# A change to a kernel

A Trainium2 kernel in raw Bass. Each change is traced through the code before it is run; then its result is given, and at the end why.

## The inputs

The reference program's inputs, by name, type and shape:

~~~text
x: float32 [12500, 64]
src: int32 [212500]
dst: int32 [212500]
edge_attr_64: float32 [212500, 64]
edge_type_8: int32 [212500]
L0_gnn_W1: float32 [64, 128]
L0_gnn_b1: float32 [128]
L0_gnn_gamma: float32 [128]
L0_gnn_bn_beta: float32 [128]
L0_gnn_W2: float32 [128, 64]
L0_gnn_b2: float32 [64]
L0_gnn_scale: float32 [1]
L1_gnn_W: float32 [64, 128]
L1_gnn_b: float32 [64]
L2_gnn_W: float32 [64, 64]
L2_gnn_c: float32 [1]
L3_gnn_conv_weights: float32 [8, 4, 64, 16]
L3_gnn_attn_l: float32 [8, 4, 16]
L3_gnn_attn_r: float32 [8, 4, 16]
L3_gnn_h_bias: float32 [64]
~~~

## The kernel

This version passes the check below. Parts that the changes do not touch are left out, as marked.

~~~python
from contextlib import ExitStack
import concourse.bass as bass
from concourse import mybir
F32 = mybir.dt.float32
BF16 = mybir.dt.bfloat16
I32 = mybir.dt.int32
ALU = mybir.AluOpType
ACT = mybir.ActivationFunctionType
AX = mybir.AxisListType.X
N, E, D, H = 12500, 212500, 64, 128
RELS, HEADS, DH = 8, 4, 16
P = 128
NP, NB = 125, 100
# ... lines 14 to 49 left out
HALF = STEPS * W
REL_HEADS = RELS * HEADS
IDX_PIECES = 4
# ... lines 53 to 56 left out
EPS2 = 1e-15
def build(nc, x, src, dst, edge_attr, edge_type, w0a, b0a, gamma, beta, w0b, b0b, scale0,
          w1, b1, w2, c2, w3, al3, ar3, b3, out):
    with ExitStack() as whole:
# ... lines 61 to 84 left out
        def sb(name, shape, dt, ctx=whole):
            return ctx.enter_context(nc.sbuf_tensor(name, shape, dt))
        def counter(names, ctx):
            return [nc.alloc_semaphore(name=n) for n in names.split()]
# ... lines 89 to 97 left out
        X = sb("X", [NP, NB, D], F32)
        Hn = sb("Hn", [NP, NB, D], F32)
        T = sb("T", [NP, NB, D], F32)
        eps5 = sb("eps5", [NP, 1], F32)
        last_edge = sb("last_edge", [P, NB], I32)
        has_edge = sb("has_edge", [NP, NB], F32)
        inv_deg = sb("inv_deg", [NP, NB], F32)
# ... lines 105 to 115 left out
        def bcs(a, at, width=D):
            return a[:, :, None].broadcast_to([NP, at.stop - at.start, width])
# ... lines 118 to 129 left out
        def load_indices(sp, rows, sems, pieces=range(IDX_PIECES)):
# ... lines 131 to 139 left out
            def step(ins):
                count[0] += 1
                ins.then_inc(sem, 1)
                eng.wait_ge(sem, count[0])
            return step
        def layernorm_std(act, small, eps5, var_ready, std_ready, k=1, at=slice(0, NB)):
            act.wait_ge(var_ready, k)
            nc.scalar.activation(small[:, 1, at], small[:, 1, at], ACT.Sqrt, bias=eps5, scale=1.0 / D).then_inc(std_ready, 1)
        def layernorm_relu(dve, step, small, xin, hout, var_ready, std_ready, k=1, at=slice(0, NB)):
            v = nc.vector
            m, r, xa, ha, ta = small[:, 0, at], small[:, 1, at], xin[:, at, :], hout[:, at, :], T[:, at, :]
            step(v.reduce_sum(m, xa, AX))
            step(v.scalar_tensor_tensor(ha, bcs(m, at), -1.0 / D, xa, ALU.mult, ALU.add))
            step(v.tensor_tensor(ta, ha, ha, ALU.mult))
            step(v.reduce_sum(r, ta, AX))
            dve.sem_inc(var_ready, 1)
            dve.wait_ge(std_ready, k)
            step(v.reciprocal(r, r))
            step(v.scalar_tensor_tensor(ha, ha, 0.0, bcs(r, at), ALU.max, ALU.mult))
# ... lines 159 to 173 left out
        with nc.cleanup_on_exit(), ExitStack() as ctx:
# ... lines 175 to 195 left out
            QB = NB // 4
            LN_ACT = 10
            stats = sb("stats", [NP, 2, QB, 6], F32, ctx)
# ... lines 199 to 393 left out
        def slot_free(eng, sem, c, each=1, ago=2):
# ... lines 395 to 403 left out
        def softmax_edges(layer):
# ... lines 405 to 408 left out
            with nc.cleanup_on_exit(), ExitStack() as ctx:
                def psum(name, shape):
                    return ctx.enter_context(nc.psum_tensor(f"{name}_{layer}", shape, F32))
                def buf(name, shape, dt=F32):
                    return sb(f"{name}_{layer}", shape, dt, ctx)
                def sem(name):
                    return nc.alloc_semaphore(name=f"{name}_{layer}")
# ... lines 416 to 478 left out
                with nc.Block() as block:
# ... lines 480 to 749 left out
                    def _(act):
                        a = nc.scalar
                        def widen(c, b, r):
                            act.wait_ge(got_rows[b], r * ROWS + ROWS)
                            slot_free(act, turned, c)
                            for h, at in ((0, 0), (1, HEADS + 2 * D)):
                                ins = a.activation(
# ... lines 757 to 759 left out
                        def move(c, b, r):
                            act.wait_ge(turned, c + 1)
                            if rel:
                                slot_free(act, bent, c, ago=1)
                                a.activation(score_c[:, :], ps_score[:, c % SCORES, :], ACT.Copy).then_inc(moved, 1)
                            else:
                                a.activation(ps_score[:, c % SCORES, :], ps_score[:, c % SCORES, :], ACT.Relu).then_inc(moved, 1)
# ... lines 767 to 771 left out
                        def copy_out(c, b, r):
                            act.wait_ge(back, c + 1)
                            slot_free(act, put[b], r, each=32, ago=1)
                            for j in range(2):
                                ins = a.activation(out_e[:, b, :, :, j * D:(j + 1) * D],
                                                   ps_out[:, j, :].rearrange("p (k h f) -> p h k f", k=TILES, h=HALVES), ACT.Copy)
                            ins.then_inc(copied, 1)
# ... lines 779 to 785 left out
                        else:
                            def low_hots(c, b, r):
                                slot_free(act, counted, c)
                                for g in range(PARTS):
                                    at = g * PC + c
                                    ins = a.activation(hot_low[:, b % 2, g, :], numbers[:, :], ACT.Square, bias=minus_low[:, at:at + 1])
                                ins.then_inc(parted_low, 1)
                                act.wait_ge(parted_low, c + 1)
                                a.activation(hot_low[:, b % 2, :, :], hot_low[:, b % 2, :, :], ACT.Relu, scale=-1.0, bias=1.0).then_inc(lowed, 1)
                            def node_ends(s):
                                if s == STEPS + 3:
                                    act.wait_ge(flipped, 1)
                                    a.activation(upto_t[:, :], ps_upto, ACT.Copy).then_inc(upto_ready, 1)
# ... lines 799 to 802 left out
        def mean_edges():
            with nc.cleanup_on_exit(), ExitStack() as ctx:
                def buf(name, shape, dt=F32):
                    return sb(f"m_{name}", shape, dt, ctx)
                def psum(name, shape):
                    return ctx.enter_context(nc.psum_tensor(f"m_{name}", shape, F32))
                def sem(name):
                    return nc.alloc_semaphore(name=f"m_{name}")
                MOST = -(-PC // PERIOD)
                same_b = buf("same_b", [P, SLOTS, W], BF16)
                rows = buf("rows", [P, SLOTS, TILES, HALVES * D])
                sums = buf("sums", [P, 2, W])
                out_e = buf("out_e", [P, SLOTS, HALVES, TILES, D])
# ... lines 816 to 821 stand in the diff
                low_i = buf("low_i", [P, PC], I32)
                high_i = buf("high_i", [P, 2, PC], I32)
                minus_low = buf("minus_low", [P, PARTS, PC])
                high_f = buf("high_f", [P, PARTS, PC])
# ... lines 826 to 831 left out
                ps_base = psum("ps_base", [P, W])
                ps_columns = psum("ps_columns", [P, W])
                ps_sort = psum("ps_sort", [P, W])
                got_mask, got_rows, put = ([sem(f"{n}{b}") for b in range(SLOTS)] for n in
# ... lines 836 to 843 stand in the diff
                    return (w * PC) // PERIOD
                def of_turn(w):
                    return range(cum(w), cum(w + 1))
                def unrolled(sort, *stages):
# ... lines 848 to 853 left out
                def buffer_free(eng, g, w):
                    before = g * PC + cum(w - 1) if w else (g - 1) * PC + cum(PERIOD - 1)
                    if before > 0:
                        eng.wait_ge(placed, before)
                with nc.Block() as block:
                    @block.sync
                    def _(sp):
                        def load(c, b, r):
                            slot_free(sp, summed, c, ago=SLOTS)
                            sp.sem_inc(issue, 1)
                            for h in range(HALVES):
                                sp.dma_start(same_b[h * D:(h + 1) * D, b, :],
                                             row(same, c + h * STEPS).broadcast_to([D, W])).then_inc(got_mask[b], 16)
                        def store(c, b, r):
                            sp.wait_ge(copied, c + 1)
# ... lines 869 to 874 stand in the diff
                        last_b = sp.value_load(cross_i[0:1, 0:1], min_val=HALF, max_val=EP - 1)
                        sp.dma_start(state_b[:, 0:1], scan1[bass.ds(last_b, 1), :].rearrange("a f -> f a"),
                                     allow_slow_non_contiguous=True).then_inc(got_b, 16)
                        sp.wait_ge(merged, 1)
# ... lines 879 to 895 left out
                    def _(pe):
# ... lines 897 to 908 left out
                        def sort(p, w):
# ... lines 910 to 912 left out
                            pe.wait_ge(marked, g * PERIOD + w + 1)
                            pe.wait_ge(lowered, g * PERIOD + w + 1)
                            if w == 0 and g > 0:
                                pe.wait_ge(emptied, g)
                            for j, n in enumerate(of_turn(w)):
                                nc.tensor.matmul(ps_sort[:, 0:SORTED], hot_low[:, w % 2, j, :], hot_high[:, w % 2, j, :],
                                                 start=n == 0, stop=n == PC - 1).then_inc(placed, 1)
                        unrolled(sort, (0, to_columns), (1, to_rows))
                    @block.scalar
                    def _(act):
# ... lines 923 to 932 left out
                        def keep(g):
                            act.wait_ge(placed, g * PC + PC)
                            a.activation(in_runs[:, g, :], ps_sort[:, 0:SORTED], ACT.Copy).then_inc(emptied, 1)
                        def sort(p, w):
# ... lines 937 to 943 left out
                            for j, n in enumerate(of_turn(w)):
                                ins = a.activation(hot_low[:, w % 2, j, :], numbers[:, :], ACT.Square, bias=minus_low[:, g, n:n + 1])
                            ins.then_inc(squared, 1)
                            act.wait_ge(squared, g * PERIOD + w + 1)
                            for j, n in enumerate(of_turn(w)):
                                at = g * PC + n
                                ins = a.activation(hot_low[:, w % 2, j, :], hot_low[:, w % 2, j, :], ACT.Relu,
                                                   bias=record[:, at:at + 1], scale=slope[:, at:at + 1])
# ... lines 952 to 956 left out
                    def _(dve):
# ... lines 958 to 963 left out
                        v.tensor_copy(ps_columns[:, 0:SORTED], columns[:, :]).then_inc(spread, 1)
                        dve.wait_ge(seeded, 3)
                        dve.wait_ge(spread, 1)
# ... lines 967 to 974 left out
                        def divide(g):
                            count = [0]
                            def step(ins):
                                count[0] += 1
                                ins.then_inc(split, 1)
                                dve.wait_ge(split, g * 5 + count[0])
                            dve.wait_ge(ranked, g * PC + PC)
# ... lines 982 to 987 left out
                        def sort(p, w):
                            g = p - 1
                            if w == 0:
                                if g >= 0:
                                    divide(g)
                                if p < PARTS:
                                    v.tensor_copy(ps_base[:, 0:BLOCKS], base[:, p, :]).then_inc(based, 1)
                                    dve.wait_ge(based, p + 1)
                            if g >= 0:
                                buffer_free(dve, g, w)
                                n0, n1 = cum(w), cum(w + 1)
                                v.tensor_tensor(hot_high[:, w % 2, 0:n1 - n0, :], ps_columns[:, None, 0:SORTED].broadcast_to([P, n1 - n0, SORTED]),
                                                high_f[:, g, n0:n1][:, :, None].broadcast_to([P, n1 - n0, SORTED]),
                                                ALU.is_equal).then_inc(marked, 1)
                            if p < PARTS:
                                for n in of_turn(w):
                                    at = p * PC + n
                                    if at >= 4:
                                        dve.wait_ge(ranked, at - 3)
                                    v.scalar_tensor_tensor(junk[:, at % 4, 0:BLOCKS + n], cat[:, p, 0:BLOCKS + n], cat[:, p, BLOCKS + n:BLOCKS + n + 1],
# ... lines 1008 to 1013 stand in the diff
        def hyperbolic_edges(c_col, inv_sqrt_c):
            with nc.cleanup_on_exit(), ExitStack() as ctx:
                def buf(name, shape, dt=F32):
                    return sb(f"h_{name}", shape, dt, ctx)
                def psum(name, shape):
                    return ctx.enter_context(nc.psum_tensor(f"h_{name}", shape, F32))
                def sem(name):
                    return nc.alloc_semaphore(name=f"h_{name}")
# ... lines 1022 to 1044 left out
                got_near, got_rows, put = ([sem(f"{n}{b}") for b in range(SLOTS)] for n in ("got_near", "got_rows", "put"))
                upright, got_map, placed, spread, cleared, split, compared, turned, moved, expanded, apart, squared, spaced, rooted, bounded, \
                    weighed, messaged, multiplied, ran, u_step, c_turn, d_step, r_step, l_step, issue, issue_a, pe_turn = (sem(n) for n in (
                        "upright got_map placed spread cleared split compared turned moved expanded apart squared spaced rooted bounded "
                        "weighed messaged multiplied ran u_step c_turn d_step r_step l_step issue issue_a pe_turn").split())
                HB = BT // 2
                def halves_of(ps, width):
                    return ps[:, :, 0:HB * width].rearrange("p t (k f) -> p t k f", f=width)
                def by_halves(a):
                    return a.rearrange("p (t k) f -> p t k f", t=2)
                with nc.Block() as block:
                    @block.sync
                    def _(sp):
                        sp.dma_start(block_s[:, :], block_g.rearrange("(a n) -> a n", a=1)).then_inc(got_map, 16)
                        sp.dma_start(goes_on[:, :], goes_g.rearrange("(a n) -> a n", a=1).broadcast_to([P, NT])).then_inc(got_map, 16)
# ... lines 1060 to 1117 left out
                    def _(act):
# ... lines 1119 to 1122 left out
                        def square(c, b, r):
                            act.wait_ge(apart, c + 1)
                            a.activation(diff[:, :, :], diff[:, :, :], ACT.Square).then_inc(squared, 1)
                        def root(c, b, r):
# ... lines 1127 to 1147 left out
                    def _(dve):
# ... lines 1149 to 1155 left out
                            def step(ins):
                                count[0] += 1
                                assert count[0] <= length
                                ins.then_inc(sem, 1)
                                dve.wait_ge(sem, c * length + count[0])
                            return step
                        for t in range(2):
# ... lines 1163 to 1167 left out
                            for h in range(2):
                                m = min(W, n - h * W)
                                ins = v.tensor_copy(rec_i[:, h * W:h * W + m], ps_hot[:, h, 0:m])
# ... lines 1171 to 1177 left out
                        def compare(c, b, r):
                            slot_free(dve, multiplied, c, ago=SLOTS)
                            dve.sem_inc(c_turn, 1)
                            for t in range(2):
                                ins = v.tensor_tensor(hot[:, b, t * HB:(t + 1) * HB, :], ps_place[:, :].rearrange("p (k n) -> p k n", n=P),
# ... lines 1183 to 1235 left out
        GROUP = 4
        GROUPS = NB // GROUP
        DEEP = 4
        QUARTERS = 4
        FIFTHS = 5
        FIFTH = NB // FIFTHS
        def fifth(q):
            return slice(q * FIFTH, (q + 1) * FIFTH)
# ... lines 1244 to 1249 left out
        class Linear:
            def __init__(self, ctx, name, K, M, banks_of=None, tall=None):
# ... lines 1252 to 1258 left out
                else:
                    self.ps_t = ctx.enter_context(nc.psum_tensor(f"{name}_ps_t", [K, 2, 512], F32))
                    self.ps_y = ctx.enter_context(nc.psum_tensor(f"{name}_ps_y", [NP, 2, 2 if self.wide else 1, 512], F32))
# ... lines 1262 to 1302 left out
        def spread_row(a, parts):
            return a.rearrange("(a n) -> a n", a=1).broadcast_to([parts, a.shape[0]])
        def finish_softmax():
            with nc.cleanup_on_exit(), ExitStack() as ctx:
# ... lines 1307 to 1323 left out
                got_w, ran, sq_ready, rooted, u_ready, turned, moved, hidden, biased, mean_ready, var_done, \
                    std_in, std_out, scaled, relued, z_ready, z_taken, var_ready, std_ready, normed, put, a_step = counter(
# ... lines 1326 to 1364 left out
                with nc.Block() as block:
# ... lines 1366 to 1544 left out
                    def _(act):
# ... lines 1546 to 1548 left out
                        for g in range(GROUPS + 1):
# ... lines 1550 to 1556 left out
                            if g >= 1:
                                h = g - 1
                                act.wait_ge(hidden, h + 1)
                                a.activation(Y[:, h * COLS:(h + 1) * COLS], ps_y[:, h % 2, 0:COLS], ACT.Identity,
                                             bias=cols[:, 0:1], accum_out=y_sums[:, h:h + 1]).then_inc(biased, 1)
# ... lines 1562 to 1566 left out
                        a.activation(cols[:, 7:8], cols[:, 7:8], ACT.Identity, bias=eps_h[:, :], scale=1.0 / N).then_inc(var_done, 1)
                        act.wait_ge(var_done, 3)
                        a.activation(cols[:, 4:5], cols[:, 4:5], ACT.Sqrt, bias=cols[:, 7:8], scale=1.0 / N).then_inc(std_out, 1)
                        act.wait_ge(scaled, 1)
                        for q in range(FIFTHS + 2):
                            for z0, z1, _ in (each for each in zgroups if each[2] == q):
                                a.activation(Y[:, z0 * NP:z1 * NP], Y[:, z0 * NP:z1 * NP], ACT.Relu, bias=cols[:, 6:7],
                                             scale=cols[:, 5:6]).then_inc(relued, 1)
                            if q >= 2:
                                layernorm_std(act, small, eps5[:, :], var_ready, std_ready, q - 1, piece(q - 2))
        def atanh_over(dve, step, sem_in, sem_out, k, y, norm, s, out_f, at=slice(0, NB)):
# ... lines 1578 to 1588 left out
            step(v.tensor_tensor(l1, l1, l2, ALU.subtract))
            step(v.tensor_scalar(l1, l1, 0.5, None, ALU.mult))
            step(v.tensor_scalar(q, q, 0.03, None, ALU.is_lt))
            step(v.tensor_tensor(out_f, out_f, l1, ALU.subtract))
            step(v.tensor_tensor(out_f, out_f, q, ALU.mult))
            step(v.tensor_tensor(out_f, out_f, l1, ALU.add))
            step(v.reciprocal(l2, norm))
            step(v.tensor_tensor(out_f, out_f, l2, ALU.mult))
        def logarithms(act, sem_in, sem_out, k, s, at=slice(0, NB)):
            act.wait_ge(sem_in, k)
            nc.scalar.activation(s[:, 1, at], s[:, 0, at], ACT.Ln, bias=1.0)
            nc.scalar.activation(s[:, 2, at], s[:, 0, at], ACT.Ln, bias=1.0, scale=-1.0).then_inc(sem_out, 1)
        def norms(dve, step, src_rows, out_n, sem_in, sem_out, k, at=slice(0, NB)):
            step(nc.vector.tensor_tensor(T[:, at, :], src_rows, src_rows, ALU.mult))
            step(nc.vector.reduce_sum(out_n, T[:, at, :], AX))
            dve.sem_inc(sem_in, 1)
            dve.wait_ge(sem_out, k)
        def clip_norm(step, norm, limit, factor_out, tmp):
            v = nc.vector
            step(v.tensor_scalar(tmp, norm, limit, None, ALU.max))
            step(v.reciprocal(factor_out, tmp))
            step(v.tensor_scalar(factor_out, factor_out, limit, None, ALU.mult))
            step(v.tensor_tensor(norm, norm, factor_out, ALU.mult))
        def finish_mean():
            with nc.cleanup_on_exit(), ExitStack() as ctx:
                TURNS = 3
                RING = TURNS * FIFTH
                G = sb("G1", [NP, RING, 2 * D], F32, ctx)
# ... lines 1617 to 1623 stand in the diff
                lin1 = Linear(ctx, "lin1", 2 * D, D)
                lin2 = Linear(ctx, "lin2", D, D)
                ps_w = lin1.ps_t[:, 0, 0:D]
                gathered = counter("n1_gathered0 n1_gathered1 n1_gathered2 n1_gathered3 n1_gathered4", ctx)
                got_w, ran, agg_ready, w_turned, w_moved, var_ready, std_ready, ask_root, root, ask_tanh, \
# ... lines 1629 to 1636 stand in the diff
                    @block.sync
# ... lines 1638 to 1644 stand in the diff
                        load_indices(sp, src3, [got_idx])
                        for h, at in enumerate(halves):
                            sp.wait_ge(tabled, h + 1)
                            for some in (slice(0, EVEN), slice(EVEN, NP)):
                                sp.dma_start(nodes(table2[0:N, :])[some, at, :], table[some, at, :]).then_inc(put, 16)
                        sp.wait_ge(scattered, 16 * PARTS * NK)
                        whole_q, rest_q = NT // P, NT % P
                        sp.dma_start(recs[:, 0:whole_q, :], perm[0:whole_q * P * P // RUN, :].rearrange(
                            "(q t r) a -> t q (r a)", t=P, r=P // RUN)).then_inc(got_rec, 16)
                        sp.dma_start(recs[0:rest_q, whole_q, :], perm[whole_q * P * P // RUN:TRASH, :].rearrange(
                            "(t r) a -> t (r a)", r=P // RUN)).then_inc(got_rec, 16)
                        sp.wait_ge(put, 64)
                        sp.wait_ge(got_rec, 32)
                        sp.wait_ge(got_final, 16)
                        sp.wait_ge(got_idx, 16 * HALVES * IDX_PIECES)
                    @block.gpsimd
                    def _(pool):
                        gather_last(pool, table_p[:, :, 0:D], scan1, gathered, EQUAL)
                        scatter_runs(pool, scattered)
                        for q in range(FIFTHS):
                            pool.wait_ge(gathered[q], 16 * FIFTH)
# ... lines 1666 to 1676 stand in the diff
                                pe.wait_ge(p_ready, q)
                                lin2.pe(pe, G[:, :, 0:D], w_p[:, :], (q - 1) * EACH, q * EACH, RING)
                    @block.scalar
                    def _(act):
# ... lines 1681 to 1687 stand in the diff
                            a.activation(tile, tile, ACT.Sqrt).then_inc(root, 1)
                        def tanhs(k, to, of):
                            act.wait_ge(ask_tanh, k)
                            a.activation(to, of, ACT.Tanh).then_inc(tanhed, 1)
                        def keep(lo, hi):
                            for g in range(lo, hi):
                                act.wait_ge(lin2.multiplied, g + 1)
                                a.activation(table[:, g * GROUP:(g + 1) * GROUP, 0:D],
                                             lin2.ps_y[:, g % 2, 0, 0:GROUP * D].rearrange("p (b f) -> p b f", f=D),
                                             ACT.Copy).then_inc(lin2.taken, 1)
                        def project(lo, hi, first):
                            for g in range(lo, hi):
# ... lines 1700 to 1729 stand in the diff
                    def _(dve):
                        v = nc.vector
# ... lines 1732 to 1748 stand in the diff
                            lin1.take(dve, lambda g, y: v.tensor_tensor(
# ... lines 1750 to 1803 stand in the diff
                acc = sb("acc_s", [NP, NB, ACC2], F32, ctx)
                w_p = sb("w3_all", [P, RELS, ROW3], F32, ctx)
                w_all = w_p[0:D, :, :]
                al = sb("al", [D, RELS * HEADS * DH], F32, ctx)
                ar = sb("ar", [D, RELS * HEADS * DH], F32, ctx)
# ... lines 1809 to 1812 left out
                lin3 = Linear(ctx, "lin3", D, RELS * ROW3, tall=P)
                got_acc = counter("n2_got_acc0 n2_got_acc1 n2_got_acc2 n2_got_acc3", ctx)
                got_w, ran, var_ready, std_ready, ask_root, root, ask_tanh, tanhed, ask_exp, exped, h_ready, blank = counter(
                    "n2_got_w n2_ran n2_var_ready n2_std_ready n2_ask_root n2_root n2_ask_tanh n2_tanhed "
                    "n2_ask_exp n2_exped n2_h n2_blank", ctx)
                put = counter("n2_put0 n2_put1 n2_put2 n2_put3", ctx)
                put_v, copied = counter("n2_putv n2_copied", ctx)
                PIECE_ROWS = P // BLOCK_PIECES
                sums_b = sb("sums_b", [BLOCKS, BLOCK_PIECES, PIECE_ROWS * ACC2], F32, ctx)
                got_sums = counter("n2_got_sums0 n2_got_sums1 n2_got_sums2 n2_got_sums3", ctx)
                numbered, kept = counter("n2_numbered n2_kept", ctx)
                EACH = NB // QUARTERS
                den, fac, tmp, zn, th, nf = (s[:, j, :] for j in range(4, 10))
                with nc.Block() as block:
                    @block.sync
                    def _(sp):
                        for r in range(RELS):
                            sp.dma_start(w_all[:, r, HEADS:HEADS + D].rearrange("p (h d) -> p h d", h=HEADS),
                                         w3[r].rearrange("h i d -> i h d")).then_inc(got_w, 16)
                        for t, a in ((al, al3), (ar, ar3)):
                            sp.dma_start(t[:, :], spread_row(a.rearrange("r h d -> (r h d)"), D)).then_inc(got_w, 16)
                        by_block = acc_g.rearrange("(b j n) f -> b j (n f)", b=BLOCKS, j=BLOCK_PIECES)
                        for j in range(BLOCK_PIECES):
                            sp.wait_ge(got_sums[j], 16)
                            for some in (slice(0, BLOCKS - BLOCKS % 16), slice(BLOCKS - BLOCKS % 16, BLOCKS)):
                                sp.dma_start(by_block[some, j, :], sums_b[some, j, :]).then_inc(kept, 16)
                        sp.wait_ge(kept, 32 * BLOCK_PIECES)
# ... lines 1840 to 1910 left out
                    def _(dve):
                        v = nc.vector
                        step = stepper(dve, ran)
                        c_, sc_, isc_, clip_c_ = (c_cols[0:NP, j:j + 1] for j in range(4))
# ... lines 1915 to 1921 left out
                        for q in range(QUARTERS):
# ... lines 1923 to 1925 left out
                            f1, f2, t1, n1 = fac[:, at], nf[:, at], tmp[:, at], zn[:, at]
# ... lines 1927 to 1947 left out
        def finish_relational():
            with nc.cleanup_on_exit(), ExitStack() as ctx:
                G_p = sb("G3", [P, NB, 2 * D], F32, ctx)
                G = G_p[0:NP, :, :]
                b_row = sb("b3_row", [NP, D], F32, ctx)
                gathered = counter("n3_gathered0 n3_gathered1 n3_gathered2 n3_gathered3 n3_gathered4", ctx)
                got_w, ran, done, put = counter("n3_got_w n3_ran n3_done n3_put", ctx)
# ... lines 1955 to 2012 left out
~~~

## The check

Each version is built for the chip and then run in the instruction-level simulator with its race detector on. The run must end, and the outputs must be finite and agree with the reference within bounds. A version can fail by a data race, a semaphore race, a deadlock, NaN or inf, wrong values, a read of memory that it has not written, or a refusal by the build. The simulator fills memory that was never written with NaN and refuses most reads of bytes that still belong to an earlier tile.

## Change 1, to the kernel above

~~~diff
--- before.py
+++ after.py
@@ -816,6 +816,7 @@
                 zeros = buf("zeros", [P, ZERO_ROWS * REL_HEADS])
                 state_b = buf("state_b", [D, 1])
                 joined = buf("joined", [D, 1])
+                b_row = buf("b1_row", [NP, D])
                 junk = buf("junk", [P, 4, BLOCKS + PC])
                 slot_f = buf("slot_f", [P, PARTS, PC])
                 slot_i = buf("slot_i", [P, PC], I32)
@@ -836,8 +837,8 @@
                                                     ("got_mask", "got_rows", "put"))
                 seeded, turned, summed, back, copied, issue, blank, cleared, got_b, merged, put_cross = (sem(n) for n in (
                     "seeded turned summed back copied issue blank cleared got_b merged put_cross").split())
-                named, spread, based, ranked, split, marked, squared, lowered, placed, emptied = (sem(n) for n in (
-                    "named spread based ranked split marked squared lowered placed emptied").split())
+                named, spread, based, ranked, split, marked, squared, lowered, placed, emptied, got_bias, biased = (sem(n) for n in (
+                    "named spread based ranked split marked squared lowered placed emptied got_bias biased").split())
                 END = (STEPS - 1) % 2
                 ROWS = 16 * HALVES * TILES
                 def cum(w):
@@ -869,6 +870,7 @@
                             sp.sem_inc(issue, 1)
                             for h in range(HALVES):
                                 sp.dma_start(edge_rows(scan1, c + h * STEPS), out_e[:, b, h, :, :]).then_inc(put[b], 16)
+                        sp.dma_start(b_row[:, :], spread_row(b1, NP)).then_inc(got_bias, 16)
                         steps(sp, STEPS, (0, load), (3, store))
                         for b in range(SLOTS):
                             sp.wait_ge(put[b], 32 * (STEPS // SLOTS))
@@ -1008,6 +1010,9 @@
                                                            ps_base[:, 0:BLOCKS + n], ALU.is_equal, ALU.mult,
                                                            accum_out=slot_f[:, p, n:n + 1]).then_inc(ranked, 1)
                         unrolled(sort, (0, segment_sums))
+                        dve.wait_ge(got_bias, 16)
+                        v.tensor_tensor(X[:, :, :], X[:, :, :], b_row[:, None, :].broadcast_to([NP, NB, D]), ALU.add).then_inc(biased, 1)
+                        dve.wait_ge(biased, 1)
                         dve.wait_ge(summed, STEPS)
                         dve.wait_ge(got_b, 16)
                         v.tensor_tensor(joined[:, :], sums[0:D, END, W - 1:W], state_b[:, :], ALU.add).then_inc(merged, 1)
@@ -1617,7 +1622,8 @@
                 w_rows = sb("w1_rows", [D, 2 * D], F32, ctx)
                 w_t = sb("w1_t", [2 * D, D], F32, ctx)
                 w_p = sb("w2_s", [D, D], F32, ctx)
-                b_row = sb("b1_row", [NP, D], F32, ctx)
+                eps2_c = sb("eps2_c", [NP, 1], F32, ctx)
+                stats = sb("n1_stats", [NP, FIFTH, 6], F32, ctx)
                 s = sb("s1", [NP, 12, NB], F32, ctx)
                 table_p = sb("table2_s", [P, NB, ROW2], F32, ctx)
                 table = table_p[0:NP, :, :]
@@ -1629,8 +1635,12 @@
                     tanhed, ask_log, logged, p_ready, put, tabled, c_ready, c_root, scattered = counter(
                         "n1_got_w n1_ran n1_agg n1_wturned n1_wmoved n1_var_ready n1_std_ready n1_ask_root "
                         "n1_root n1_ask_tanh n1_tanhed n1_ask_log n1_logged n1_p n1_put n1_tabled n1_cready n1_croot n1_scattered", ctx)
-                got_final, got_idx, got_rec = counter("n1_got_final n1_got_idx n1_got_rec", ctx)
+                got_final, got_idx, got_rec, kept, normed, scaled, squared, spread, bent, doubled = counter(
+                    "n1_got_final n1_got_idx n1_got_rec n1_kept n1_normed n1_scaled n1_squared n1_spread n1_bent n1_doubled", ctx)
                 nf, s1, tmp, th, np_, s2, k1, tn = (s[:, j, :] for j in range(4, 12))
+                free = [ps[:, j, 0, GROUP * D + k * P:GROUP * D + k * P + NB] for ps in (lin1.ps_y, lin2.ps_y)
+                        for j in range(2) for k in range(2)]
+                by_deg, less_mean, by_std, by_f, by_p, by_k, by_tanh, by_log = free
                 EACH = GROUPS // FIFTHS
                 halves = [slice(h * NB // 2, (h + 1) * NB // 2) for h in range(2)]
                 with nc.Block() as block:
@@ -1638,7 +1648,6 @@
                     def _(sp):
                         sp.dma_start(w_rows[:, :], w1).then_inc(got_w, 16)
                         sp.dma_start(w_p[:, :], w2).then_inc(got_w, 16)
-                        sp.dma_start(b_row[:, :], spread_row(b1, NP)).then_inc(got_w, 16)
                         sp.dma_start(c_cols[:, 0:1], spread_row(c2, P)).then_inc(got_w, 16)
                         sp.dma_start(final_q[:, :], final_g.rearrange("(b j n) -> b j n", b=BLOCKS, j=BLOCK_PIECES)[:, :, 0],
                                      allow_slow_non_contiguous=True).then_inc(got_final, 16)
@@ -1666,11 +1675,12 @@
                         pool.wait_ge(scattered, 16 * PARTS * NK)
                     @block.tensor
                     def _(pe):
-                        pe.wait_ge(got_w, 64)
+                        pe.wait_ge(got_w, 48)
                         nc.tensor.transpose(ps_w, w_rows[:, :], ident[0:D, 0:D]).then_inc(w_turned, 1)
                         pe.wait_ge(w_moved, 1)
                         for q in range(FIFTHS + 1):
                             if q < FIFTHS:
+                                pe.wait_ge(kept, q + 1)
                                 pe.wait_ge(agg_ready, q + 1)
                                 lin1.pe(pe, G, w_t[:, :], q * EACH, (q + 1) * EACH, RING)
                             if q:
@@ -1681,7 +1691,7 @@
                         a = nc.scalar
                         act.wait_ge(w_turned, 1)
                         a.activation(w_t[:, :], ps_w, ACT.Copy).then_inc(w_moved, 1)
-                        act.wait_ge(got_w, 64)
+                        act.wait_ge(got_w, 48)
                         a.activation(c_cols[:, 1:2], c_cols[:, 0:1], ACT.Sqrt).then_inc(c_root, 1)
                         def roots(k, tile):
                             act.wait_ge(ask_root, k)
@@ -1700,30 +1710,49 @@
                                 lin2.act(act, g, g + 1)
                                 if g > first:
                                     keep(g - 1, g)
+                        def keep_rows(q):
+                            a.activation(G[:, fifth(q % TURNS), D:2 * D], Hn[:, fifth(q), :], ACT.Copy).then_inc(kept, 1)
+                        def square(k, to, of):
+                            act.wait_ge(scaled, k)
+                            a.activation(to, of, ACT.Square, bias=eps2_c[:, :]).then_inc(squared, 1)
+                        for q in range(TURNS):
+                            keep_rows(q)
                         lin1.act(act, 0, EACH)
                         for q in range(FIFTHS):
-                            at, more = fifth(q), q + 1 < FIFTHS
+                            at, here, more, first = fifth(q), fifth(q % TURNS), q + 1 < FIFTHS, (q - 1) * EACH
                             if q:
-                                project((q - 1) * EACH, q * EACH - 1, (q - 1) * EACH)
+                                project(first, first + 2, first)
                             layernorm_std(act, s, eps5[:, :], var_ready, std_ready, q + 1, at)
                             if q:
-                                project(q * EACH - 1, q * EACH, (q - 1) * EACH)
-                                keep(q * EACH - 1, q * EACH)
+                                project(first + 2, first + 3, first)
+                            square(2 * q + 1, T[:, at, :], Hn[:, at, :])
+                            if q:
+                                project(first + 3, first + EACH, first)
+                                keep(first + EACH - 1, first + EACH)
                             roots(2 * q + 1, nf[:, at])
                             if more:
                                 lin1.act(act, (q + 1) * EACH, (q + 1) * EACH + 2)
                             tanhs(q + 1, th[:, at], nf[:, at])
                             if more:
                                 lin1.act(act, (q + 1) * EACH + 2, (q + 1) * EACH + 3)
+                            square(2 * q + 2, T[:, at, :], G[:, here, 0:D])
                             roots(2 * q + 2, np_[:, at])
                             if more:
                                 lin1.act(act, (q + 1) * EACH + 3, (q + 2) * EACH)
+                            if 0 < q < TURNS:
+                                keep_rows(q + 2)
                         logarithms(act, ask_log, logged, 1, s)
                         project((FIFTHS - 1) * EACH, FIFTHS * EACH, (FIFTHS - 1) * EACH)
                         keep(FIFTHS * EACH - 1, FIFTHS * EACH)
                         for h, at in enumerate(halves):
+                            q = table[:, at, 0:D]
+                            act.wait_ge(spread, h + 1)
+                            a.activation(T[:, at, :], q, ACT.Square).then_inc(doubled, 1)
                             roots(2 * FIFTHS + 2 * h + 1, tn[:, at])
                             tanhs(FIFTHS + h + 1, th[:, at], tmp[:, at])
+                            act.wait_ge(bent, h + 1)
+                            a.activation(T[:, at, :], q, ACT.Square).then_inc(doubled, 1)
+                            a.activation(Hn[:, at, :], q, ACT.Square, bias=eps2_c[:, :]).then_inc(doubled, 1)
                             roots(2 * FIFTHS + 2 * h + 2, nf[:, at])
                             logarithms(act, ask_log, logged, h + 2, s, at)
                     @block.vector
@@ -1732,17 +1761,40 @@
                         step = stepper(dve, ran)
                         c, sc, isc, clip_c = (c_cols[:, j:j + 1] for j in range(4))
                         c_, sc_, isc_, clip_c_ = (c_cols[0:NP, j:j + 1] for j in range(4))
+                        step(v.memset(eps2_c[:, :], EPS2))
+                        step(v.tensor_tensor(by_deg, inv_deg[:, :], has_edge[:, :], ALU.mult))
                         dve.wait_ge(c_root, 1)
                         step(v.reciprocal(isc, sc))
                         step(v.tensor_scalar(clip_c, isc, CLIP, None, ALU.mult))
-                        step(v.tensor_tensor(k1, inv_deg[:, :], has_edge[:, :], ALU.mult))
-                        step(v.tensor_tensor(X[:, :, :], X[:, :, :], b_row[:, None, :].broadcast_to([NP, NB, D]), ALU.add))
+                        step(v.memset(table[:, :, D + 1], 1.0))
                         def aggregate(q):
                             at, here = fifth(q), fifth(q % TURNS)
-                            step(v.tensor_copy(G[:, here, D:2 * D], Hn[:, at, :]))
                             dve.wait_ge(gathered[q], 16 * FIFTH)
-                            step(v.tensor_tensor(G[:, here, 0:D], table[:, at, 0:D], bcs(k1[:, at], at), ALU.mult))
+                            step(v.tensor_tensor(G[:, here, 0:D], table[:, at, 0:D], bcs(by_deg[:, at], at), ALU.mult))
                             dve.sem_inc(agg_ready, 1)
+                        def normalize(q):
+                            at = fifth(q)
+                            m, r, mid, dev = less_mean[:, at], s[:, 1, at], s[:, 0, at], by_std[:, at]
+                            mean_e, mean_o, m2_e, m2_o = stats[:, :, 1], stats[:, :, 4], stats[:, :, 2], stats[:, :, 5]
+                            for j in range(FIFTH):
+                                ins = v.bn_stats(stats[:, j, :], X[:, q * FIFTH + j, :])
+                            step(ins)
+                            step(v.tensor_tensor(mid, mean_e, mean_o, ALU.subtract))
+                            step(v.tensor_tensor(mid, mid, mid, ALU.mult))
+                            step(v.tensor_tensor(r, m2_e, m2_o, ALU.add))
+                            step(v.scalar_tensor_tensor(r, mid, float(D // 4), r, ALU.mult, ALU.add))
+                            dve.sem_inc(var_ready, 1)
+                            step(v.tensor_tensor(m, mean_e, mean_o, ALU.add))
+                            step(v.scalar_tensor_tensor(Hn[:, at, :], bcs(m, at), -0.5, X[:, at, :], ALU.mult, ALU.add))
+                            dve.wait_ge(std_ready, q + 1)
+                            step(v.reciprocal(dev, r))
+                            step(v.scalar_tensor_tensor(Hn[:, at, :], Hn[:, at, :], 0.0, bcs(dev, at), ALU.max, ALU.mult))
+                            dve.sem_inc(scaled, 1)
+                        def lengths(k, out_n, at):
+                            dve.wait_ge(squared, k)
+                            step(v.reduce_sum(out_n, T[:, at, :], AX))
+                            dve.sem_inc(ask_root, 1)
+                            dve.wait_ge(root, k)
                         aggregate(0)
                         for q in range(FIFTHS):
                             at, here = fifth(q), fifth(q % TURNS)
@@ -1750,54 +1802,60 @@
                                 X[:, g * GROUP:(g + 1) * GROUP, :], X[:, g * GROUP:(g + 1) * GROUP, :],
                                 y[:, 0, 0:GROUP * D].rearrange("p (b f) -> p b f", f=D), ALU.add), q * EACH, (q + 1) * EACH)
                             dve.wait_ge(lin1.taken, (q + 1) * EACH)
-                            layernorm_relu(dve, step, s, X, Hn, var_ready, std_ready, q + 1, at)
+                            normalize(q)
                             if q + 1 < FIFTHS:
                                 aggregate(q + 1)
                             p = G[:, here, 0:D]
-                            step(v.tensor_scalar(p, Hn[:, at, :], EPS2, None, ALU.add))
-                            norms(dve, step, p, nf[:, at], ask_root, root, 2 * q + 1, at)
+                            lengths(2 * q + 1, nf[:, at], at)
                             clip_norm(step, nf[:, at], CLIP, s1[:, at], tmp[:, at])
                             dve.sem_inc(ask_tanh, 1)
                             step(v.reciprocal(tmp[:, at], nf[:, at]))
                             step(v.tensor_tensor(s1[:, at], s1[:, at], tmp[:, at], ALU.mult))
                             dve.wait_ge(tanhed, q + 1)
-                            step(v.tensor_tensor(s1[:, at], s1[:, at], th[:, at], ALU.mult))
-                            step(v.tensor_tensor(p, p, bcs(s1[:, at], at), ALU.mult))
-                            step(v.tensor_scalar(p, p, EPS2, None, ALU.add))
-                            norms(dve, step, p, np_[:, at], ask_root, root, 2 * q + 2, at)
+                            step(v.tensor_tensor(by_f[:, at], s1[:, at], th[:, at], ALU.mult))
+                            step(v.scalar_tensor_tensor(p, Hn[:, at, :], EPS2, bcs(by_f[:, at], at), ALU.add, ALU.mult))
+                            dve.sem_inc(scaled, 1)
+                            lengths(2 * q + 2, np_[:, at], at)
                             clip_norm(step, np_[:, at], CLIP, s2[:, at], tmp[:, at])
-                            step(v.tensor_tensor(p, p, bcs(s2[:, at], at), ALU.mult))
+                            step(v.tensor_copy(by_p[:, at], s2[:, at]))
+                            step(v.scalar_tensor_tensor(p, p, EPS2, bcs(by_p[:, at], at), ALU.add, ALU.mult))
                             dve.sem_inc(p_ready, 1)
                         step(v.tensor_scalar(tmp, np_, sc_, None, ALU.mult))
                         atanh_over(dve, step, ask_log, logged, 1, tmp, np_, s, k1)
-                        step(v.tensor_scalar(k1, k1, isc_, None, ALU.mult))
+                        step(v.tensor_scalar(by_k, k1, isc_, None, ALU.mult))
                         for h, at in enumerate(halves):
                             dve.wait_ge(lin2.taken, -(-at.stop // GROUP))
                             q, g = table[:, at, 0:D], table[:, at, D + 2:ROW2]
                             f1, f2, t1, n1, k_ = s1[:, at], s2[:, at], tmp[:, at], tn[:, at], k1[:, at]
-                            step(v.tensor_tensor(q, q, bcs(k_, at), ALU.mult))
-                            norms(dve, step, q, n1, ask_root, root, 2 * FIFTHS + 2 * h + 1, at)
+                            step(v.tensor_tensor(q, q, bcs(by_k[:, at], at), ALU.mult))
+                            dve.sem_inc(spread, 1)
+                            dve.wait_ge(doubled, 3 * h + 1)
+                            step(v.reduce_sum(n1, T[:, at, :], AX))
+                            dve.sem_inc(ask_root, 1)
+                            dve.wait_ge(root, 2 * FIFTHS + 2 * h + 1)
                             clip_norm(step, n1, clip_c_, f1, t1)
                             step(v.tensor_scalar(t1, n1, sc_, None, ALU.mult))
                             dve.sem_inc(ask_tanh, 1)
                             step(v.reciprocal(f2, t1))
                             step(v.tensor_tensor(f1, f1, f2, ALU.mult))
                             dve.wait_ge(tanhed, FIFTHS + h + 1)
-                            step(v.tensor_tensor(f1, f1, th[:, at], ALU.mult))
-                            step(v.tensor_tensor(q, q, bcs(f1, at), ALU.mult))
-                            step(v.tensor_tensor(T[:, at, :], q, q, ALU.mult))
+                            step(v.tensor_tensor(by_tanh[:, at], f1, th[:, at], ALU.mult))
+                            step(v.tensor_tensor(q, q, bcs(by_tanh[:, at], at), ALU.mult))
+                            dve.sem_inc(bent, 1)
+                            dve.wait_ge(doubled, 3 * h + 2)
                             step(v.reduce_sum(f1, T[:, at, :], AX))
                             step(v.tensor_scalar(f1, f1, c_, None, ALU.mult))
                             step(v.tensor_scalar(table[:, at, D], f1, -1.0, 1.0, ALU.mult, ALU.add))
-                            step(v.tensor_scalar(g, q, EPS2, None, ALU.add))
-                            norms(dve, step, g, nf[:, at], ask_root, root, 2 * FIFTHS + 2 * h + 2, at)
+                            dve.wait_ge(doubled, 3 * h + 3)
+                            step(v.reduce_sum(nf[:, at], Hn[:, at, :], AX))
+                            dve.sem_inc(ask_root, 1)
+                            dve.wait_ge(root, 2 * FIFTHS + 2 * h + 2)
                             clip_norm(step, nf[:, at], CLIP, f1, t1)
                             step(v.tensor_scalar(t1, nf[:, at], sc_, None, ALU.mult))
                             atanh_over(dve, step, ask_log, logged, h + 2, t1, nf[:, at], s, k_, at)
                             step(v.tensor_tensor(f1, f1, k_, ALU.mult))
-                            step(v.tensor_scalar(f1, f1, sc_, None, ALU.mult))
-                            step(v.tensor_tensor(g, g, bcs(f1, at), ALU.mult))
-                            step(v.memset(table[:, at, D + 1], 1.0))
+                            step(v.tensor_scalar(by_log[:, at], f1, sc_, None, ALU.mult))
+                            step(v.scalar_tensor_tensor(g, q, EPS2, bcs(by_log[:, at], at), ALU.add, ALU.mult))
                             dve.sem_inc(tabled, 1)
         def finish_hyperbolic():
             with nc.cleanup_on_exit(), ExitStack() as ctx:
~~~

### Trace

1. The diff, in order.
- `mean_edges`: new SBUF `b_row` [NP, D]; new semaphores `got_bias`, `biased`.
- SP loads `b1` into `b_row` (`got_bias` +16). VectorE waits for it, adds it into `X`, and waits on `biased`.
- `finish_mean`: `b_row` goes; `eps2_c` [NP, 1] and `stats` [NP, 20, 6] arrive; new counters `kept normed scaled squared spread bent doubled`.
- Eight 100-column views `by_*` are cut from `lin1.ps_y` and `lin2.ps_y`.
- One `got_w` DMA goes; both waits change from 64 to 48.
- TensorE waits `kept >= q + 1` before `lin1.pe`.
- ScalarE gains `keep_rows` (`Hn` into `G[..., D:2D]`), `square`, and three Squares per half.
- VectorE gains `normalize` (with `bn_stats`) and `lengths`, and keeps its per-row factors in the PSUM views.

2. `got_w`. The remaining DMAs are `w_rows`, `w_p` and `c_cols`: 3 × 16 = 48. Both waits ask for the full count, so no partial sum meets them.

3. Bias in `mean_edges`. Does the add read `b_row` early? `dve.wait_ge(got_bias, 16)` precedes it, and `dve.wait_ge(biased, 1)` completes it inside the block. No printed line of `mean_edges` touches `X` otherwise.

4. Placement of the views. `ps_y` is [NP, 2, 1, 512] fp32, so each `j` is one 2 KiB bank. `GROUP * D` = 256. View k = 0 covers columns 256–355 and k = 1 covers 384–483. Linear results use columns 0–255.
- `lin1` bank 0: `by_deg`, `less_mean`; bank 1: `by_std`, `by_f`.
- `lin2` bank 0: `by_p`, `by_k`; bank 1: `by_tanh`, `by_log`.

The bytes are disjoint from the results, but the banks are shared, and 125 partitions span all four quadrants. The Trainium skill, "PSUM — Partial Sum Buffer", states that two engines in one bank × quadrant at once collide even on disjoint columns, and that the guard must be by bank. Every VectorE access to a view must therefore be ordered against TensorE writes and ScalarE reads of that bank.

5. Operand legality. Each changed VectorE instruction has at most one PSUM tensor input (`bcs(by_deg)`, `bcs(m)`, `bcs(dev)`, `bcs(by_f)`, `bcs(by_p)` and the rest), and every PSUM write is fp32. Matmuls that open a group clear written-bits, not data, so the view contents survive. `bn_stats` takes 64 elements and gives 6; the Trainium skill does not say how the six fields are laid out. With even/odd halves of 32, M2 = M2e + M2o + 16·(mean_e − mean_o)², and `D // 4` = 16 agrees. The mean (mean_e + mean_o)/2 agrees with `-0.5`.

6. `lin1` banks, trip q = 0 (EACH = 25 / 5 = 5, groups 0–4). `by_deg` is written before `aggregate(0)` and read in it before `dve.sem_inc(agg_ready, 1)`, which TensorE needs first. `normalize(0)` starts after `dve.wait_ge(lin1.taken, 5)`, so groups 0–4 are finished. TensorE cannot begin group 5 before `agg_ready >= 2`, which comes after `normalize(0)` and the `by_deg` read of `aggregate(1)`. `less_mean`, `by_std` and `by_deg` are thereby fenced on every trip.

7. `by_f`, trip q = 0. After `aggregate(1)` raises `agg_ready` to 2, TensorE runs groups 5–9. With the `g % 2` banking printed in `keep`, group 5 writes `lin1.ps_y` bank 1. The body of `Linear` is left out. ScalarE runs `roots(1)`, then `lin1.act(act, 5, 7)`, then `tanhs(1)`. So the moves for groups 5 and 6 are issued just before the tanh, which releases TensorE's product for group 5.

VectorE waits `tanhed >= 1`, then runs `step(v.tensor_tensor(by_f[:, at], s1[:, at], th[:, at], ALU.mult))`, a write to bank 1, and then reads `bcs(by_f[:, at], at)` in a 20 × 64 instruction.

Does anything order these against the group 5 matmul? VectorE's waits since `agg_ready` are `squared >= 1`, `root >= 1`, `tanhed >= 1` and its own `ran`. All come from ScalarE or VectorE. A ScalarE wait for the group 5 product is not printed, and the one `multiplied` wait shown belongs to `lin2`. VectorE waits for group 5 only in `lin1.take` of trip 1, after the `by_f` accesses. TensorE, for its part, waits for no VectorE signal later than `agg_ready >= 2` before group 5: the bank's previous result, group 3, was taken long before. The write of bank 1 by TensorE and the write and read of bank 1 by VectorE are unordered. Trips 1 to 3 repeat this: in trip 1, groups 10 and 11 are both free to run, and 11 is odd. Trip 4 has no further `lin1` work.

8. `by_p`, `lin2` bank 0, trip q = 1. `lin2` groups 0–4 run after `p_ready >= 1`. ScalarE executes `keep(4, 5)`, which waits `lin2.multiplied >= 5`, before `roots(3)`. VectorE waits `root >= 3` and `>= 4` before writing `by_p`, so the matmuls are complete. The copy in `keep` precedes those roots on ScalarE's queue. The next `lin2` group needs `p_ready`, raised after the `by_p` read. This one is fenced.

9. Halves. For h = 0, `dve.wait_ge(lin2.taken, 13)` is already met. `by_k` (bank 0) is written after `logged >= 1`, and ScalarE then runs `project(20, 25, 20)` and `keep(24, 25)`, reading both `lin2` banks while TensorE writes them. VectorE's write of `by_k` and its read `bcs(by_k[:, at], at)` wait for neither. That is a second bank conflict. `by_tanh` and `by_log` follow `doubled >= 1`, which ScalarE raises after `keep(24, 25)`.

10. `eps2_c`. The memset completes before any `scaled` increment, and `square` waits on `scaled`.

11. `keep_rows` against `Hn` and `G`. `kept` counts: 3 at the start, then q = 1 gives `keep_rows(3)` and q = 2 gives `keep_rows(4)`, total 5, matching TensorE's last wait of 5. `normalize(q)` overwrites `Hn` fifth q after `lin1.taken`, which depends on `kept >= q + 1`. `keep_rows(3)` overwrites slot 0, columns D:2D, long after `lin1` read fifth 0. `lin2` reads only columns 0:D.

12. Counts. `scaled` and `squared` rise twice per trip, to 10, and k = 2q + 1, 2q + 2 match. `square(2q + 2)` rewrites `T` after `scaled >= 2q + 2`, which follows the earlier `reduce_sum`. `doubled` rises three per half, 6 in total, from one engine; the waits are 1, 2, 3 and 4, 5, 6. In trip 0 VectorE's `squared >= 1` needs only `scaled >= 1`, raised in `normalize(0)`, so no cycle forms.

13. Weighing. The counts, operands and arithmetic close. Two faults remain, both unordered accesses to one PSUM bank by different engines on disjoint columns. The first met is `by_f` in `lin1.ps_y` bank 1 against the group 5 matmul in trip 0. The second is `by_k` in `lin2.ps_y` bank 0 against the even groups of 20–24. Neither has an ordering line on any schedule. The run should stop with a PSUM bank conflict, reported as a data race.

Verdict before the run: it fails with a data race (chance of passing: 14 in 100).

### Result

The version failed with a data race.

~~~text
PsumBankConflict: PSUM bank conflict (core 0): DVE WRITE(lin1_ps_y) and the earlier PE WRITE(lin1_ps_y) both use PSUM bank 3, partitions 0-31, and nothing orders them: the earlier instruction is PE instruction #9024 and engine DVE is only synchronized with PE instructions through #9020.
Prior Instruction I-46163 :  PE Matmult out=[dt.float32@lin1_ps_y_set+704:[[1024, 125], [1, 64]]] in=[dt.float32@w1_t_set:[[64, 128], [1, 64]], dt.float32@lin1_rows_t_set+875:[[1000, 128], [1, 125]]] start_tensor_calc=True stop_tensor_calc=True tile_size=(128, 128) tile_position=(0, 0)  update:S[lin1_multiplied]++1
Current Instruction I-47039 : DVE TensorTensor wait:S[n1_tanhed]>=1 out=[dt.float32@lin1_ps_y_set+896:[[1024, 125], [1, 20]]] in=[dt.float32@s1_set+500:[[1200, 125], [1, 20]], dt.float32@s1_set+700:[[1200, 125], [1, 20]]] op=AluOpType.mult  update:S[n1_ran]++1
~~~

## Trying a fix

Step 7 found this: DVE's write at `lin1_ps_y` offset 896 is `by_f`, and PE #9024 is a product in PSUM bank 3, beyond #9020. Step 9's `by_k` has the same slip. Exchanging the two names puts each view in a bank that is idle while it is used.

~~~diff
--- before.py
+++ after.py
@@ -1641,5 +1641,5 @@
                 free = [ps[:, j, 0, GROUP * D + k * P:GROUP * D + k * P + NB] for ps in (lin1.ps_y, lin2.ps_y)
                         for j in range(2) for k in range(2)]
-                by_deg, less_mean, by_std, by_f, by_p, by_k, by_tanh, by_log = free
+                by_deg, less_mean, by_std, by_k, by_p, by_f, by_tanh, by_log = free
                 EACH = GROUPS // FIFTHS
                 halves = [slice(h * NB // 2, (h + 1) * NB // 2) for h in range(2)]
~~~

`by_f` joins `by_p`: ScalarE finishes the previous trip's last `keep` before `roots(2 * q + 1, ...)`, which VectorE awaits, and the next `lin2` products need `p_ready`. `by_k` now follows every `lin1.take`, so no `lin1` product remains. No wait, count or space total changes, and no deadlock is added. The left-out body of `Linear` and a fault hidden behind the first one are the remaining risks, both modest. Chance of passing: 85 in 100.

The patched version passed the check.

The run confirms that the exchange clears the message and that nothing behind it fails; the patched version was not run on a chip. It cures the fault by placement and adds no wait. The `by_k` half was not tested alone. Nothing of the change is given up. "Every `lin1.take`" holds: `by_k` is written after the trip loop. Another place to mend is a VectorE wait before `by_f` for the `lin1.multiplied` count that covers the released odd group (5 in trip 0, 11 in trip 1). It would leave `by_k` to be mended apart. It was not run, and it also needs TensorE to hold back the next odd group until VectorE has taken this one, which stands in left-out lines. That the product count rises once per group in the left-out body of `Linear` is likely.

## Why change 1 failed

The rule that decides the case is the one that step 4 takes from the Trainium skill, "PSUM — Partial Sum Buffer": order is needed per bank × quadrant, even on disjoint columns. Before the change the `by_f` product went to `s1` and the `by_k` product to `k1`, both in SBUF, so neither write could meet a matmul. On a chip, an overlap in time raises `PSUM_COLLISION`, and a colliding VectorE write is mostly dropped.

The trace in hindsight. Step 7 decided it and holds, on step 4's placement of the views. Step 8 supplied the idle period of `lin2` bank 0 that the exchange uses for `by_f`, and step 7's remark that trip 4 has no further `lin1` work supplied the one for `by_k`.

Several steps rested on left-out lines. Step 4 assumed `self.wide` is false, which the message's row of 1024 settles for `lin1`. Step 7 took `lin1`'s banking and waits from `keep`, without the body of `Linear`; the message shows VectorE unsynchronized with that matmul, though it does not print the group number. Step 5 guessed the `bn_stats` field layout; the patched version keeps the `normalize` lines and passed the check, which supports that layout in the simulator. Step 9 relied on the unseen `logged` wait in `atanh_over`; no run showed its `by_k` conflict, since the first fault stopped the run and the patch moved both views at once.

To carry over. When a change parks VectorE scratch in unused columns of a PSUM bank that holds matmul results, list every VectorE access to it and check for a wait chain to the matmuls and ScalarE reads of that bank, including those of the next pipelined group. Disjoint columns give no protection; a different bank or different quadrants do.
